# A change to a kernel

A Trainium2 kernel in Tile for eight cores. Each change is traced through the code before it is run; then its result is given, and at the end why.

## The inputs

From the reference program:

~~~python
kernel_name = 'mk_flamingo_gated_d1_seqx_r4_4439c9'
~~~

The reference program's inputs, by name, type and shape, before any split over the cores:

~~~text
x: bfloat16 [4, 512, 512]
ctx_2048: bfloat16 [4, 512, 512]
g_xattn: bfloat16 [1]
g_ffn: bfloat16 [1]
L0_ffn_Wa: bfloat16 [512, 1536]
L0_ffn_Wp: bfloat16 [512, 512]
L0_ffn_w_std: bfloat16 [16]
L0_ffn_w_rec: bfloat16 [16]
~~~

## The kernel

This version passes the check below.

~~~python
import contextlib
import functools
import numpy as np
import ml_dtypes
import concourse.bass as bass
from concourse import mybir
from concourse.libnrt import PhysicalAddress, get_dma_mask_from_physical, logical_to_physical_core_id
ALU = mybir.AluOpType
ACT = mybir.ActivationFunctionType
AX = mybir.AxisListType
BF = mybir.dt.bfloat16
F16 = mybir.dt.float16
F32 = mybir.dt.float32
I32 = mybir.dt.int32
I16 = mybir.dt.int16
POOL = mybir.EngineType.Pool
SP = mybir.EngineType.SP
SUM_LO, SUM_HI = 1e-28, 1e28
RND = float(1.5 * 2**30)
def input_shard_spec():
    return {
        "x": (("core_a", "core_b"), None, None),
        "ctx_2048": (("core_a", "core_b"), "hbm", None),
    }
def _const_table():
    t = np.zeros((128, 512), np.float32)
    p = np.arange(128)
    t[:, 0:128] = np.eye(128)
    t[:, 128:256] = p[:, None] <= p[None, :]
    for h in range(16):
        mine = p // 32 == h % 4
        t[h, 256:384] = mine & (p % 32 < 24)
        t[h, 384:512] = mine & (p % 32 >= 24)
    return t.astype(ml_dtypes.bfloat16)
def _half_table():
    t = np.zeros((2, 16, 10), np.float32)
    for m in range(2):
        for i in range(8):
            t[m, 8 * m + i, i // 4] = 1.0
            t[m, 8 * m + i, 2 + i] = 1.0
    return t.reshape(32, 10).astype(ml_dtypes.bfloat16)
@functools.cache
def _phys(logical, node):
    return logical_to_physical_core_id(logical, node, trn_type="TRN2")
@functools.cache
def _mask(a, b):
    return get_dma_mask_from_physical(a, b)
def _route(arm, r):
    lg = arm.logical
    dst = _phys(lg - lg % 8 + r, arm.node_id_4)
    pa = PhysicalAddress.from_phys(dst)
    m = _mask(arm.pa.phys, dst)
    return dict(pid=pa.pnc, routing_id=pa.rid, dma_engine_mask=m), bin(m).count("1")
def kernel(tc, ins, outs):
    nc = tc.nc
    v, s, g, pe = nc.vector, nc.scalar, nc.gpsimd, nc.tensor
    out = outs[0]
    ctab = nc.inline_tensor(_const_table(), name="ctab")
    htab = nc.inline_tensor(_half_table(), name="htab")
    s.preload_act_table_set("natural_log_exp_and_others")
    h = nc.sync.snap(nc.sync.partition_id() % 2)
    with tc.sbuf_pool(name="sb", bufs=1) as sb, tc.psum_pool(name="ps", bufs=1) as ps:
        def psA(dt=F32, shape=(128, 512)):
            return ps.tile(list(shape), dt, tag="A", bufs=6, name="A")
        def psO(dt, shape):
            return ps.tile(list(shape), dt, tag="O", bufs=2, name="O")
        def T(shape, dt, name):
            return sb.tile(list(shape), dt, name=name)
        wqr = T([128, 2, 4, 256], BF, "wqr")
        xnr = [T([128, 2, 4, 128], BF, f"xnr{a}") for a in range(2)]
        xr = T([128, 2, 2, 256], BF, "xr")
        yr = [T([128, 2, 2, 256], BF, "yrA"), T([128, 2, 2, 128], BF, "yrC"), T([128, 2, 2, 128], BF, "yrD")]
        ev01 = [T([128, 8, 256], BF, f"ev{t}") for t in range(2)]
        ev = [[T([128, 2, 256], BF, f"ev{t}{b}") for b in range(4)] for t in (2, 3)]
        flags = T([1, 8, 32], F32, "flags")
        cb = T([128, 512], BF, "cb")
        hs = T([16, 10], BF, "hs")
        xt = T([128, 2, 512], BF, "xt")
        ct = T([128, 2, 512], BF, "ct")
        wqk = T([128, 4, 2, 192], BF, "wqk")
        wlo = T([128, 4, 2, 64], BF, "wlo")
        wv = T([128, 4, 256], BF, "wv")
        wp = T([128, 4, 256], BF, "wp")
        gg = T([128, 2], BF, "gg")
        wsr = T([16, 2], BF, "wsr")
        c_in = ins["ctx_2048"][0].rearrange("(j p) d -> j p d", p=128)
        x_in = ins["x"][0].rearrange("(a two p) d -> two a p d", two=2, p=128)
        wa_in = ins["L0_ffn_Wa"].rearrange("(k p) c -> p k c", p=128)
        for j in range(2):
            s.dma_start(out=ct[:, j], in_=c_in[j])
        s.dma_start(out=cb[:], in_=ctab[:])
        for a in range(2):
            nc.sync.dma_start(out=xt[:, a], in_=x_in[bass.ds(h, 1), a][0])
        nc.sync.dma_start(out=gg[:, 0:1], in_=ins["g_xattn"][:].unsqueeze(0).to_broadcast([128, 1]))
        nc.sync.dma_start(out=gg[:, 1:2], in_=ins["g_ffn"][:].unsqueeze(0).to_broadcast([128, 1]))
        nc.sync.dma_start(out=wsr[:, 0:1], in_=ins["L0_ffn_w_std"][:].unsqueeze(1))
        nc.sync.dma_start(out=wsr[:, 1:2], in_=ins["L0_ffn_w_rec"][:].unsqueeze(1))
        nc.sync.dma_start(out=hs[:], in_=htab.rearrange("(h p) c -> h p c", h=2)[bass.ds(h, 1)][0])
        for i in range(2):
            nc.sync.dma_start(out=wlo[:, :, i], in_=wa_in[:, :, 1280 + 128 * i:1408 + 128 * i][:, :, bass.ds(h * 64, 64)])
        for i in range(2):
            nc.sync.dma_start(out=wqk[:, :, i], in_=wa_in[:, :, 384 * i:384 * i + 384][:, :, bass.ds(h * 192, 192)])
        nc.sync.dma_start(out=wv[:], in_=wa_in[:, :, 768:1280][:, :, bass.ds(h * 256, 256)])
        ident = cb[:, 0:128]
        cst = T([128, 4], F32, "cst")
        v.memset(cst[:, 1:2], 1e-5)
        VA = T([128, 4, 8, 33], BF, "VA")
        g.memset(VA[:, :, :, 32:33], 1.0)
        tg = T([128, 2], F32, "tg")
        tg1 = T([128, 1], F32, "tg1")
        with tc.collective(
            replica_groups=[list(range(8))], sems=18,
            shared_outs=[wqr[:], flags[:], xr[:], *[t[:] for t in (*xnr, *yr, *ev01, *ev[0], *ev[1])]],
        ) as cc:
            def send(parts, engines=(POOL,)):
                for arm in tc.SwitchCoreId(list(engines)):
                    k = arm.logical % 8
                    total = {}
                    for sem, dst, src, r, acq in parts(k & 1, k):
                        kw, inc = _route(arm, r)
                        cc.remote_dma(dst, src, remote_sem=cc.sems[sem], **kw)
                        total.setdefault(sem, [0, acq])[0] += inc
                    for sem, (inc, acq) in total.items():
                        cc.wait_inc(cc.sems[sem], inc, acquire=[acq])
            ms = contextlib.ExitStack()
            ms.enter_context(tc.manual_schedule(engines={mybir.EngineType.DVE, mybir.EngineType.Activation, mybir.EngineType.PE, POOL}))
            am = T([128, 8], BF, "am")
            am1 = T([8, 1], F32, "am1")
            amB = T([8, 128], BF, "amB")
            wq, wdq = (T([128, 4, 2], F32, n) for n in ("wq", "wdq"))
            wh = T([128, 4, 2, 128], F16, "wh")
            wo = T([128, 4, 2, 128], BF, "wo")
            st = T([128, 4, 6], F32, "st")
            mv = T([128, 2, 2], F32, "mv")
            nm = T([128, 2], F32, "nm")
            rs = T([128, 2], F32, "rs")
            xm = T([128, 2, 512], F32, "xm")
            ax, xs, xq, xdq = (T([128, 2, 4], F32, n) for n in ("ax", "xs", "xq", "xdq"))
            xh = T([128, 2, 512], F16, "xh")
            xb = T([128, 2, 512], BF, "xb")
            u16 = T([16, 1], F32, "u16")
            uB = T([16, 128], BF, "uB")
            u8 = T([128, 8], F32, "u8")
            wc = T([16, 2], F32, "wc")
            r16 = T([16, 2, 2], BF, "r16")
            qs = T([128, 2], F32, "qs")
            wh8 = T([128, 4, 2, 8, 32], BF, "wh8")
            df = T([128, 4, 8, 8], F32, "df")
            b4 = lambda ap: ap.rearrange("p (b c) -> p b c", b=4)
            f4 = lambda ap: ap.rearrange("p k j c -> p (k j) c")
            bc = lambda ap: ap.rearrange("p k j -> p (k j)").unsqueeze(2).to_broadcast([128, 4, 128])
            hd = lambda ap: ap.rearrange("p k (h d) -> p k h d", h=8)
            def busy(n):
                scr = psO(F32, (128, 512))
                for _ in range(n):
                    pe.matmul(scr[:], lhsT=ident, rhs=cb[:], start=True, stop=True)
            idle = [0]
            def warm(tile):
                n, flat = idle[0], tile[:]
                idle[0] = 0
                if len(flat.shape) > 2:
                    flat = flat.rearrange("p a b -> p (a b)") if len(flat.shape) == 3 else flat.rearrange("p a b c -> p (a b c)")
                w = flat.shape[1]
                while n >= 64:
                    c = min(w, n, 512)
                    if tile.dtype == BF:
                        c = 128
                        pe.transpose(flat[:, 0:128], cb[:, 128:256], ident)
                    else:
                        pe.matmul(flat[:, 0:c], lhsT=ident, rhs=cb[:, 0:c], start=True, stop=True)
                    n -= c
            def rnd(ap):
                w = ap.bitcast(I16)
                v.tensor_scalar(out=w, in0=w, scalar1=RND, scalar2=RND, op0=ALU.add, op1=ALU.subtract)
            def deq_x(eng, a):
                eng.tensor_tensor(out=b4(xb[:, a]), in0=b4(xh[:, a]), in1=xdq[:, a].unsqueeze(2).to_broadcast([128, 4, 128]), op=ALU.mult)
            def center(a):
                s.activation(out=xm[:, a], in_=xt[:, a], func=ACT.Identity, bias=nm[:, a:a + 1])
            def amax_x(a):
                v.tensor_reduce(out=ax[:, a], in_=b4(xm[:, a]), axis=AX.X, op=ALU.max, apply_absolute_value=True)
            g.tensor_scalar(out=u16[:], in0=wsr[:, 1:2], scalar1=0.1, scalar2=None, op0=ALU.is_gt)
            g.tensor_scalar(out=wc[:], in0=wsr[:], scalar1=1e-8, scalar2=None, op0=ALU.max)
            g.tensor_copy(out=uB[:], in_=u16[:].to_broadcast([16, 128]))
            for i in range(2):
                g.tensor_scalar(out=r16[:, i], in0=hs[:, 0:2], scalar1=wc[:, i:i + 1], scalar2=None, op0=ALU.mult)
            xqT = T([128, 2, 4, 128], BF, "xqT")
            x1 = T([128, 2, 512], BF, "x1")
            xn = T([128, 2, 512], BF, "xn")
            xno = T([128, 2, 4, 128], BF, "xno")
            st2 = T([128, 3, 6], F32, "st2")
            mv2 = T([128, 2, 2], F32, "mv2")
            rs2 = T([128, 2], F32, "rs2")
            nb = T([128, 1], F32, "nb")
            bank = {}
            def ctx_amax(j):
                v.tensor_reduce(out=am[:, 4 * j:4 * j + 4], in_=b4(ct[:, j]), axis=AX.X, op=ALU.max, apply_absolute_value=True)
            def turn_ctx(j):
                if j == 0:
                    bank["w"] = [psA(BF, (128, 2, 2, 128)) for _ in range(2)]
                for kb in range(4):
                    pe.transpose(bank["w"][kb // 2][:, kb % 2, j], ct[:, j, kb * 128:kb * 128 + 128], ident)
            def turn_amax():
                bank["am"] = amT = psA(BF, (8, 128))
                pe.transpose(amT[:], am[:], ident)
            def block_amax():
                v.tensor_reduce(out=am1[:], in_=bank["am"][:], axis=AX.X, op=ALU.max)
            def spread_amax():
                v.tensor_copy(out=amB[:], in_=am1[:].to_broadcast([8, 128]))
            def share_amax():
                bank["amP"] = amP = psA(F32, (128, 8))
                pe.matmul(amP[:], lhsT=amB[:], rhs=cb[0:8, 0:8], start=True, stop=True)
                busy(8)
            def ctx_dequant_scale():
                v.tensor_scalar(out=wdq[:].rearrange("p k j -> p j k"), in0=bank["amP"][:].rearrange("p (j k) -> p j k", j=2),
                                scalar1=1e-6, scalar2=256.0 / 448.0, op0=ALU.max, op1=ALU.mult)
            def ctx_quant_scale():
                v.reciprocal(out=wq[:], in_=wdq[:])
            def ctx_scale():
                v.tensor_tensor(out=f4(wh[:, 0:2]), in0=f4(bank["w"][0][:]), in1=bc(wq[:, 0:2]), op=ALU.mult)
            def ctx_scale_act(kb):
                for j in range(2):
                    s.activation(out=wh[:, kb, j], in_=bank["w"][1][:, kb - 2, j], func=ACT.Copy, scale=wq[:, kb, j:j + 1])
            def ctx_dequant(eng, kb):
                if eng == "POOL":
                    g.tensor_tensor(out=wo[:, kb], in0=wh[:, kb], in1=wdq[:, kb].unsqueeze(2).to_broadcast([128, 2, 128]), op=ALU.mult)
                else:
                    for j in range(2):
                        scaled(eng, wo[:, kb, j], wh[:, kb, j], wdq[:, kb, j:j + 1])
            def exchange_ctx():
                flat = wo[:].rearrange("p k j c -> p (k j c)")
                send(lambda m, k: [(0, wqr[:, m].rearrange("p k c -> p (k c)"), flat, r, wqr[:]) for r in (k ^ 1, k)])
            def load_wp():
                s.activation(out=wp[:, 0, 0:1], in_=wo[:, 3, 0, 0:1], func=ACT.Copy)
                nc.sync.dma_start(out=wp[:], in_=ins["L0_ffn_Wp"].rearrange("(k p) c -> p k c", p=128)[:, :, bass.ds(h * 256, 256)])
            def tanh_exp():
                s.activation(out=tg[:], in_=gg[:], func=ACT.Exp, scale=2.0)
            def tanh_add():
                v.tensor_scalar(out=tg[:], in0=tg[:], scalar1=1.0, scalar2=None, op0=ALU.add)
            def tanh_inv():
                v.reciprocal(out=tg[:], in_=tg[:])
            def tanh_end():
                v.tensor_scalar(out=tg[:], in0=tg[:], scalar1=-2.0, scalar2=1.0, op0=ALU.mult, op1=ALU.add)
            def tanh_scaled():
                v.tensor_scalar(out=tg1[:], in0=tg[:, 0:1], scalar1=256.0 / 448.0, scalar2=None, op0=ALU.mult)
            def swap_bits():
                bank["pu"] = pu = psO(F32, (128, 8))
                pe.matmul(pu[:], lhsT=uB[:], rhs=hs[:, 2:10], start=True, stop=True)
            def col_scales():
                bank["psc"] = psc = psO(F32, (128, 2))
                for i in range(2):
                    pe.matmul(psc[:], lhsT=cb[0:16, 256 + 128 * i:384 + 128 * i], rhs=r16[:, i], start=i == 0, stop=i == 1)
            def swap_bits_out():
                s.activation(out=u8[:], in_=bank["pu"][:], func=ACT.Copy)
            def col_scales_out():
                s.activation(out=qs[:], in_=bank["psc"][:], func=ACT.Copy, scale=float(1 / np.sqrt(32.0)))
            def head_weights():
                ql, kl = hd(wlo[:, :, 0]), hd(wlo[:, :, 1])
                ub = u8[:].unsqueeze(1).unsqueeze(3).to_broadcast([128, 4, 8, 8])
                g.tensor_tensor(out=df[:], in0=kl, in1=ql, op=ALU.subtract)
                g.tensor_copy(out=wh8[:, :, 0, :, 0:24], in_=hd(wqk[:, :, 0]))
                g.tensor_copy(out=wh8[:, :, 1, :, 0:24], in_=hd(wqk[:, :, 1]))
                g.tensor_tensor(out=df[:], in0=df[:], in1=ub, op=ALU.mult)
                for i in (1, 0):
                    g.tensor_tensor(out=wh8[:, :, i, :, 24:32], in0=(ql, kl)[i], in1=df[:], op=(ALU.add, ALU.subtract)[i])
            def stats(a):
                v.bn_stats(out=st[:, a], in_=xt[:, a])
            def moments(a):
                v.bn_aggr(out=mv[:, a], in_=st[:, a])
            def minus_mean(a):
                v.tensor_scalar(out=nm[:, a:a + 1], in0=mv[:, a, 0:1], scalar1=-1.0, scalar2=None, op0=ALU.mult)
            def rstd_ln(a):
                s.activation(out=rs[:, a:a + 1], in_=mv[:, a, 1:2], func=ACT.Ln, bias=cst[:, 1:2])
            def rstd_exp(a):
                s.activation(out=rs[:, a:a + 1], in_=rs[:, a:a + 1], func=ACT.Exp, scale=-0.5)
            def act_scale(a):
                v.tensor_scalar(out=xs[:, a], in0=ax[:, a], scalar1=rs[:, a:a + 1], scalar2=1e-4, op0=ALU.mult, op1=ALU.max)
            def act_inv(a):
                v.reciprocal(out=xq[:, a], in_=xs[:, a])
            def act_quant_scale(a):
                v.tensor_scalar(out=xq[:, a], in0=xq[:, a], scalar1=rs[:, a:a + 1], scalar2=448.0 / 256.0, op0=ALU.mult, op1=ALU.mult)
            def act_dequant_scale(a):
                v.tensor_scalar(out=xdq[:, a], in0=xs[:, a], scalar1=tg1[:], scalar2=None, op0=ALU.mult)
            def act_quant(a):
                v.tensor_tensor(out=b4(xh[:, a]), in0=b4(xm[:, a]), in1=xq[:, a].unsqueeze(2).to_broadcast([128, 4, 128]), op=ALU.mult)
            def turn_x(a, e):
                bank["x", a, e] = transposes(xb[:, a], e)
            def turn_x_out(eng, a, e):
                dst, src = xqT[:, a, 2 * e:2 * e + 2], bank["x", a, e][:]
                s.activation(out=dst, in_=src, func=ACT.Copy) if eng == "ACT" else v.tensor_copy(out=dst, in_=src)
            p1s = {}
            def start_x1(a):
                p1s[a] = [psA(F32, (128, 256)) for _ in range(2)] if a == 0 else [psA()]
                w = 512 // len(p1s[a])
                for b, p in enumerate(p1s[a]):
                    pe.matmul(p[:], lhsT=ident, rhs=xt[:, a, w * b:w * b + w], start=True, stop=False)
            def xattn(a, b):
                for kb in range(4):
                    pe.matmul(p1s[a][b][:], lhsT=xqT[:, a, kb], rhs=wqr[:, b, kb] if a == 0 else wqr[:, :, kb], start=False, stop=kb == 3)
            def stats2(a, b):
                v.bn_stats(out=st2[:, 2 * a + b], in_=p1s[a][b][:])
            def moments2(a):
                v.bn_aggr(out=mv2[:, a], in_=st2[:, 0:2] if a == 0 else st2[:, 2])
            def rstd2_ln(a):
                s.activation(out=rs2[:, a:a + 1], in_=mv2[:, a, 1:2], func=ACT.Ln, bias=cst[:, 1:2])
            def rstd2_exp(a):
                s.activation(out=rs2[:, a:a + 1], in_=rs2[:, a:a + 1], func=ACT.Exp, scale=-0.5)
            def shift2():
                v.tensor_scalar(out=nb[:], in0=mv2[:, 0, 0:1], scalar1=rs2[:, 0:1], scalar2=-1.0, op0=ALU.mult, op1=ALU.mult)
            def norm2(a, b):
                w = 512 // len(p1s[a])
                dst, src = xn[:, a, w * b:w * b + w], p1s[a][b][:]
                if b == 0:
                    v.tensor_scalar(out=dst, in0=src, scalar1=mv2[:, a, 0:1], scalar2=rs2[:, a:a + 1], op0=ALU.subtract, op1=ALU.mult)
                else:
                    s.activation(out=dst, in_=src, func=ACT.Identity, scale=rs2[:, a:a + 1], bias=nb[:])
            def x1_out(a, b):
                w = 512 // len(p1s[a])
                s.activation(out=x1[:, a, w * b:w * b + w], in_=p1s[a][b][:], func=ACT.Copy)
            def transposes(src, e):
                pt = psA(BF, (128, 2, 128))
                warm(pt)
                for kb in range(2):
                    pe.transpose(pt[:, kb], src[:, (2 * e + kb) * 128:(2 * e + kb) * 128 + 128], ident)
                return pt
            def turn2(a, e):
                bank["n", a, e] = transposes(xn[:, a], e)
            def turn2_out(eng, a, e):
                dst, src = xno[:, a, 2 * e:2 * e + 2], bank["n", a, e][:]
                s.activation(out=dst, in_=src, func=ACT.Copy) if eng == "ACT" else v.tensor_copy(out=dst, in_=src)
            def exchange_xn(a):
                fl = lambda ap: ap.rearrange("p k c -> p (k c)")
                send(lambda m, k: [(1 + a, fl(xnr[a][:, m]), fl(xno[:, a]), r, xnr[a][:]) for r in (k ^ 1, k)])
            KT = T([128, 2, 2, 256], BF, "KT")
            QT = T([128, 2, 2, 256], BF, "QT")
            def proj_qk(a, i, gi):
                bank["qk", a, i, gi] = pk = psA(F32, (128, 256))
                warm(pk)
                for kt in range(4):
                    pe.matmul(pk[:], lhsT=wh8[:, kt, i, 4 * gi:4 * gi + 4].rearrange("p h d -> p (h d)"),
                              rhs=xnr[a][:, :, kt], start=kt == 0, stop=kt == 3)
            def evac_qk(eng, a, i, gi):
                pk = bank.pop(("qk", a, i, gi))
                if i == 1:
                    dst = KT[:, a, gi]
                    s.activation(out=dst, in_=pk[:], func=ACT.Copy) if eng == "ACT" else v.tensor_copy(out=dst, in_=pk[:])
                else:
                    scaled(eng, QT[:, a, gi], pk[:], qs[:, gi:gi + 1])
            def scaled(eng, dst, src, by):
                if eng == "ACT":
                    s.activation(out=dst, in_=src, func=ACT.Copy, scale=by)
                else:
                    v.tensor_scalar(out=dst, in0=src, scalar1=by, scalar2=None, op0=ALU.mult)
            def proj_v(a, j):
                bank["v", a, j] = pv = psA(F32, (128, 256))
                warm(pv)
                for kt in range(4):
                    pe.matmul(pv[:], lhsT=xnr[a][:, j, kt], rhs=wv[:, kt], start=kt == 0, stop=kt == 3)
            def evac_v(eng, a, j):
                pv = bank.pop(("v", a, j))
                scaled(eng, VA[:, 2 * a + j, :, 0:32], pv[:].rearrange("p (h d) -> p h d", h=8), tg[:, 1:2])
            CH = [(0, 1), (2,), (3,)]
            NT = [2, 1, 1]
            yb = [T([128, 2, NT[c], 128], BF, f"yb{c}") for c in range(3)]
            yo = [T([128, NT[c], 2, 128], BF, f"yo{c}") for c in range(3)]
            RL = T([128, 32], F32, "RL")
            rl = [RL[:, a:b].rearrange("p (g t h) -> p g t h", g=2, h=4) for a, b in ((0, 16), (16, 24), (24, 32))]
            def blocks(c):
                col, runs, at = 0, [], {}
                for j in range(CH[c][-1] + 1):
                    t0 = max(j, CH[c][0])
                    runs.append((j, t0, col))
                    for t in range(t0, CH[c][-1] + 1):
                        at[j, t] = col
                        col += 128
                return runs, at, col
            steps = [(c, q) for c in range(3) for q in range(4)]
            probs = {}
            def scores(k):
                c, q = steps[k]
                runs, at, w = blocks(c)
                bank["s", k] = two = [psA(), psA()]
                warm(two[0])
                for j, t0, col in runs:
                    n_t = CH[c][-1] + 1 - t0
                    for e in range(2):
                        gi, hh = (2 * q + e) // 4, (2 * q + e) % 4
                        rows = slice(32 * hh, 32 * hh + 32)
                        pe.matmul(two[e][:, col:col + 128 * n_t], lhsT=KT[rows, j // 2, gi, 128 * (j % 2):128 * (j % 2) + 128],
                                  rhs=QT[rows, t0 // 2, gi, 128 * (t0 % 2):128 * (t0 % 2) + 128 * n_t],
                                  start=True, stop=True, tile_position=(32 * hh, 0))
            def expo(k, e):
                w = blocks(steps[k][0])[2]
                probs[k, e] = P = sb.tile([128, 512], BF, tag="P", bufs=24, name="P")
                s.activation(out=P[:, 0:w], in_=bank["s", k][e][:, 0:w], func=ACT.Exp)
            def mask(k, e):
                c, P = steps[k][0], probs[k, e]
                w = blocks(c)[2]
                dg = P[:, 0:w].rearrange("p (b c) -> p b c", c=128)
                dg = dg[:, 0:3:2] if c == 0 else dg[:, w // 128 - 1:w // 128]
                v.tensor_tensor(out=dg, in0=dg, in1=cb[:, 128:256].unsqueeze(1).to_broadcast([128, NT[c], 128]), op=ALU.mult)
            def pv(k, e):
                c, q = steps[k]
                n, P = 2 * q + e, probs.pop((k, e))
                gi, hh = n // 4, n % 4
                at = blocks(c)[1]
                if ("o", c, gi) not in bank:
                    bank["o", c, gi] = psO(F32, (128, NT[c], 4, 33))
                    warm(bank["o", c, gi])
                O = bank["o", c, gi]
                for i, t in enumerate(CH[c]):
                    for j in range(t + 1):
                        pe.matmul(O[:, i, hh], lhsT=P[:, at[j, t]:at[j, t] + 128], rhs=VA[:, j, n], start=j == 0, stop=j == t)
            def inverse(c, gi):
                v.reciprocal(out=rl[c][:, gi], in_=bank["o", c, gi][:, :, :, 32])
            def normalize(c, gi):
                v.tensor_tensor(out=yb[c][:, gi].rearrange("p t (h d) -> p t h d", h=4), in0=bank["o", c, gi][:, :, :, 0:32],
                                in1=rl[c][:, gi].unsqueeze(3).to_broadcast([128, NT[c], 4, 32]), op=ALU.mult)
            def turn_y(c, gi):
                bank["y", c, gi] = py = psO(BF, (128, NT[c], 128))
                warm(py)
                for i in range(NT[c]):
                    pe.transpose(py[:, i], yb[c][:, gi, i], ident)
            def y_out(eng, c, gi):
                src = bank["y", c, gi][:]
                s.activation(out=yo[c][:, :, gi], in_=src, func=ACT.Copy) if eng == "ACT" else v.tensor_copy(out=yo[c][:, :, gi], in_=src)
            def exchange_y(c):
                f = lambda ap: ap.rearrange("p a b -> p (a b)") if NT[c] == 1 else ap.rearrange("p a b -> p (a b)")
                src = yo[c][:].rearrange("p t g c -> p (t g c)")
                send(lambda m, k: [(4 + c, f(yr[c][:, m]), src, r, yr[c][:]) for r in (k ^ 1, k)])
            def project(t):
                c = max(t - 1, 0)
                y = yr[c][:].rearrange("p m a b -> p m (a b)").rearrange("p m (t g c) -> p m t g c", t=NT[c], g=2)
                bank["po", t] = po = psA(F32, (128, 256))
                warm(po)
                pe.matmul(po[:], lhsT=ident, rhs=xr[:, t // 2, t % 2], start=True, stop=False)
                for gi in range(4):
                    pe.matmul(po[:], lhsT=y[:, gi // 2, t - CH[c][0], gi % 2], rhs=wp[:, gi], start=False, stop=gi == 3)
            def slot(t, k):
                return ev01[t][:, k] if t < 2 else ev[t - 2][k // 2][:, k % 2]
            def result(eng, t):
                po = bank.pop(("po", t))
                if eng == "ACT":
                    s.activation(out=slot(t, 0), in_=po[:], func=ACT.Copy)
                elif eng == "DVE":
                    v.tensor_copy(out=slot(t, 0), in_=po[:])
                else:
                    v.tensor_copy(out=slot(t, 0)[:, 0:128], in_=po[:, 0:128])
                    s.activation(out=slot(t, 0)[:, 128:256], in_=po[:, 128:256], func=ACT.Copy)
            scrap = T([1, 4], BF, "scrap")
            def gather(t):
                for arm in tc.SwitchCoreId([POOL, SP]):
                    k = arm.logical % 8
                    inc = [bin(_mask(_phys(arm.logical - k + r, arm.node_id_4), _phys(arm.logical - k, arm.node_id_4))).count("1") for r in range(8)]
                    if k:
                        kw, _ = _route(arm, 0)
                        cc.remote_dma(slot(t, k), slot(t, 0), remote_sem=cc.sems[7 + t if t < 2 else 4 * t + 1 + k // 2], **kw)
                        for b in range(4):
                            nc.sync.dma_start(out=scrap[0:1, b:b + 1], in_=ctab[0:1, b:b + 1])
                    elif t < 2:
                        cc.wait_inc(cc.sems[7 + t], sum(inc[1:]), acquire=[ev01[t][:]])
                        for b in range(4):
                            nc.sync.dma_start(out=out[b, 128 * t:128 * t + 128], in_=ev01[t][:, 2 * b:2 * b + 2].rearrange("p m c -> p (m c)"))
                    else:
                        for b in range(4):
                            cc.wait_inc(cc.sems[4 * t + 1 + b], sum(inc[max(1, 2 * b):2 * b + 2]), acquire=[ev[t - 2][b][:]])
                            nc.sync.dma_start(out=out[b, 128 * t:128 * t + 128], in_=ev[t - 2][b][:].rearrange("p m c -> p (m c)"))
            def sums_flag():
                ok = T([128, 2, 32], BF, "ok")
                g.tensor_scalar(out=ok[:, 0], in0=RL[:], scalar1=SUM_LO, scalar2=None, op0=ALU.is_ge)
                g.tensor_scalar(out=ok[:, 1], in0=RL[:], scalar1=SUM_HI, scalar2=None, op0=ALU.is_le)
                good = psO(F32, (1, 32))
                for i in range(2):
                    pe.matmul(good[:], lhsT=VA[:, 0, 0, 32:33], rhs=ok[:, i], start=i == 0, stop=i == 1)
                fl = T([1, 32], F32, "fl")
                v.tensor_copy(out=fl[:], in_=good[:])
                inc = cc.remote_dma_broadcast_einops(flags[:], fl[:], remote_sem=cc.sems[17], repeat="R p f -> S p R f")
                cc.wait_inc(cc.sems[17], inc, acquire=[flags[:]])
            def recompute_if_unsafe():
                worst = T([1, 1], I32, "worst")
                v.tensor_reduce(out=worst[:], in_=flags[:].rearrange("p r f -> p (r f)"), axis=AX.X, op=ALU.min)
                n_ok = nc.values_load(worst[0:1, 0:1], min_val=0, max_val=256,
                                      skip_runtime_bounds_check_because="it is a count of at most 256 by construction")
                with tc.If(n_ok < 256):
                    exact_softmax()
            def exact_softmax():
                keep = T([128, 2, 128], F32, "keep")
                kp = psA(BF, (128, 128))
                pe.transpose(kp[:], cb[:, 128:256], ident)
                v.tensor_copy(out=keep[:, 0], in_=kp[:])
                v.tensor_scalar(out=keep[:, 1], in0=kp[:], scalar1=1.0, scalar2=3e38, op0=ALU.subtract, op1=ALU.mult)
                wpf = T([128, 4, 512], BF, "wpf")
                nc.sync.dma_start(out=wpf[:], in_=ins["L0_ffn_Wp"].rearrange("(k p) c -> p k c", p=128))
                yt = T([128, 4, 256], BF, "yt")
                mine_all = T([128, 4, 512], BF, "mine_all")
                every = T([128, 8, 2048], BF, "every")
                QK = T([128, 8, 2, 512], BF, "QK")
                own = T([128, 4], F32, "own")
                for i in range(4):
                    v.tensor_reduce(out=own[:, i:i + 1], in_=ident[:, 32 * i:32 * i + 32], axis=AX.X, op=ALU.max)
                halves = lambda ap: ap.rearrange("p (a c) -> p a c", a=2)
                for n in range(8):
                    v.tensor_scalar(out=halves(QK[:, n, 0]), in0=QT[:, :, n // 4], scalar1=own[:, n % 4:n % 4 + 1], scalar2=None, op0=ALU.mult)
                    v.tensor_copy(out=halves(QK[:, n, 1]), in_=KT[:, :, n // 4])
                qk = T([128, 2, 512], BF, "qk")
                vh = T([128, 4, 33], BF, "vh")
                yh = T([128, 4, 32], BF, "yh")
                Sm = T([128, 512], F32, "Sm")
                mx = T([128, 2], F32, "mx")
                Pt = T([128, 512], BF, "Pt")
                PT = T([128, 4, 128], BF, "PT")
                with tc.For_i(0, 8) as n:
                    v.tensor_copy(out=qk[:].rearrange("p i c -> p (i c)"), in_=QK[:].rearrange("p n i c -> p n (i c)")[:, bass.ds(n, 1)][:, 0])
                    v.tensor_copy(out=vh[:], in_=VA[:, :, bass.ds(n, 1)][:, :, 0])
                    for t in range(4):
                        w = 128 * t + 128
                        S = psA()
                        pe.matmul(S[:, 0:w], lhsT=qk[:, 0, 128 * t:w], rhs=qk[:, 1, 0:w], start=True, stop=True)
                        if t > 0:
                            v.tensor_copy(out=Sm[:, 0:128 * t], in_=S[:, 0:128 * t])
                        v.tensor_tensor(out=Sm[:, 128 * t:w], in0=S[:, 128 * t:w], in1=keep[:, 0], op=ALU.mult)
                        v.tensor_tensor(out=Sm[:, 128 * t:w], in0=Sm[:, 128 * t:w], in1=keep[:, 1], op=ALU.add)
                        v.tensor_reduce(out=mx[:, 0:1], in_=Sm[:, 0:w], axis=AX.X, op=ALU.max)
                        v.tensor_scalar(out=mx[:, 0:1], in0=mx[:, 0:1], scalar1=-1.0, scalar2=None, op0=ALU.mult)
                        s.activation(out=Pt[:, 0:w], in_=Sm[:, 0:w], func=ACT.Exp, bias=mx[:, 0:1])
                        tr = psA(BF, (128, 4, 128))
                        for j in range(t + 1):
                            pe.transpose(tr[:, j], Pt[:, 128 * j:128 * j + 128], ident)
                        v.tensor_copy(out=PT[:, 0:t + 1], in_=tr[:, 0:t + 1])
                        O = psO(F32, (128, 33))
                        for j in range(t + 1):
                            pe.matmul(O[:], lhsT=PT[:, j], rhs=vh[:, j], start=j == 0, stop=j == t)
                        v.reciprocal(out=mx[:, 1:2], in_=O[:, 32:33])
                        v.tensor_scalar(out=yh[:, t], in0=O[:, 0:32], scalar1=mx[:, 1:2], scalar2=None, op0=ALU.mult)
                    v.tensor_copy(out=yt[:].rearrange("p t (n d) -> p t n d", n=8)[:, :, bass.ds(n, 1)][:, :, 0], in_=yh[:])
                for gi in range(2):
                    py = psA(BF, (128, 4, 128))
                    for t in range(4):
                        pe.transpose(py[:, t], yt[:, t, 128 * gi:128 * gi + 128], ident)
                    v.tensor_copy(out=mine_all[:, gi], in_=py[:].rearrange("p t c -> p (t c)"))
                v.tensor_copy(out=mine_all[:, 2:4], in_=x1[:])
                with tc.collective(replica_groups=[list(range(8))], shared_outs=[every[:]], sems=1) as c2:
                    inc = c2.remote_dma_broadcast_einops(every[:], mine_all[:].rearrange("p a b -> p (a b)"),
                                                         remote_sem=c2.sems[0], repeat="R p f -> S p R f")
                    c2.wait_inc(c2.sems[0], inc, acquire=[every[:]])
                eb = T([128, 2, 4, 512], BF, "eb")
                o = T([128, 4, 512], BF, "o")
                with tc.For_i(0, 4) as b:
                    v.tensor_copy(out=eb[:].rearrange("p m a c -> p (m a c)"),
                                  in_=every[:].rearrange("p (b m) f -> p b (m f)", m=2)[:, bass.ds(b, 1)][:, 0])
                    for t in range(4):
                        po = psA()
                        for gi in range(4):
                            pe.matmul(po[:], lhsT=eb[:, gi // 2, gi % 2, 128 * t:128 * t + 128], rhs=wpf[:, gi],
                                      start=gi == 0, stop=gi == 3)
                        v.tensor_tensor(out=o[:, t], in0=po[:], in1=eb[:, t % 2, 2 + t // 2], op=ALU.add)
                    nc.sync.dma_start(out=out[bass.ds(b, 1)][0].rearrange("(t p) d -> p t d", p=128), in_=o[:])
            def exchange_x1():
                send(lambda m, k: [(3, xr[:, a, m], x1[:, a, 256 * (r & 1):256 * (r & 1) + 256], r, xr[:])
                                   for a in range(2) for r in (k ^ 1, k)])
            ctx_amax(0)
            ctx_amax(1)
            turn_ctx(0)
            stats(0)
            start_x1(0)
            turn_amax()
            turn_ctx(1)
            stats(1)
            start_x1(1)
            tanh_exp()
            moments(0)
            block_amax()
            rstd_ln(0)
            minus_mean(0)
            tanh_add()
            spread_amax()
            center(0)
            moments(1)
            tanh_inv()
            share_amax()
            minus_mean(1)
            tanh_end()
            ctx_dequant_scale()
            tanh_scaled()
            rstd_ln(1)
            ctx_quant_scale()
            amax_x(0)
            center(1)
            ctx_scale()
            rstd_exp(1)
            ctx_scale_act(2)
            amax_x(1)
            rstd_exp(0)
            ctx_scale_act(3)
            rnd(wh[:, 0:2])
            act_scale(0)
            rnd(wh[:, 3:4])
            ctx_dequant("POOL", 0)
            ctx_dequant("ACT", 1)
            act_inv(0)
            act_dequant_scale(0)
            col_scales()
            act_quant_scale(0)
            swap_bits()
            rnd(wh[:, 2:3])
            ctx_dequant("POOL", 3)
            act_quant(0)
            col_scales_out()
            ctx_dequant("ACT", 2)
            act_scale(1)
            rnd(xh[:, 0])
            swap_bits_out()
            busy(5)
            load_wp()
            exchange_ctx()
            head_weights()
            act_dequant_scale(1)
            deq_x(v, 0)
            act_inv(1)
            turn_x(0, 1)
            act_quant_scale(1)
            turn_x(0, 0)
            turn_x_out("ACT", 0, 1)
            act_quant(1)
            turn_x_out("ACT", 0, 0)
            xattn(0, 1)
            rnd(xh[:, 1])
            deq_x(v, 1)
            xattn(0, 0)
            stats2(0, 1)
            turn_x(1, 0)
            turn_x(1, 1)
            stats2(0, 0)
            turn_x_out("ACT", 1, 1)
            turn_x_out("DVE", 1, 0)
            moments2(0)
            xattn(1, 0)
            rstd2_ln(0)
            rstd2_exp(0)
            shift2()
            norm2(0, 0)
            norm2(0, 1)
            stats2(1, 0)
            idle[0] = 222
            turn2(0, 0)
            x1_out(0, 0)
            turn2(0, 1)
            turn2_out("ACT", 0, 0)
            turn2_out("DVE", 0, 1)
            x1_out(0, 1)
            moments2(1)
            exchange_xn(0)
            rstd2_ln(1)
            rstd2_exp(1)
            norm2(1, 0)
            idle[0] = 2094
            proj_qk(0, 0, 1)
            x1_out(1, 0)
            proj_qk(0, 1, 0)
            evac_qk("ACT", 0, 0, 1)
            exchange_x1()
            proj_qk(0, 1, 1)
            evac_qk("DVE", 0, 1, 0)
            proj_qk(0, 0, 0)
            evac_qk("DVE", 0, 1, 1)
            turn2(1, 0)
            turn2(1, 1)
            evac_qk("DVE", 0, 0, 0)
            scores(2)
            turn2_out("ACT", 1, 1)
            turn2_out("DVE", 1, 0)
            proj_v(0, 0)
            expo(2, 0)
            exchange_xn(1)
            scores(3)
            expo(2, 1)
            mask(2, 0)
            scores(0)
            evac_v("DVE", 0, 0)
            expo(3, 0)
            proj_v(0, 1)
            mask(2, 1)
            expo(0, 0)
            mask(3, 0)
            scores(1)
            expo(3, 1)
            evac_v("DVE", 0, 1)
            proj_qk(1, 0, 0)
            expo(1, 0)
            mask(0, 0)
            mask(3, 1)
            pv(2, 0)
            expo(1, 1)
            pv(3, 0)
            pv(0, 0)
            evac_qk("DVE", 1, 0, 0)
            pv(2, 1)
            proj_qk(1, 1, 1)
            expo(0, 1)
            mask(1, 0)
            mask(1, 1)
            proj_qk(1, 0, 1)
            mask(0, 1)
            evac_qk("ACT", 1, 1, 1)
            pv(0, 1)
            pv(1, 0)
            pv(1, 1)
            evac_qk("DVE", 1, 0, 1)
            pv(3, 1)
            proj_v(1, 0)
            inverse(0, 1)
            inverse(0, 0)
            normalize(0, 1)
            scores(11)
            evac_v("ACT", 1, 0)
            normalize(0, 0)
            scores(10)
            expo(11, 0)
            turn_y(0, 0)
            scores(7)
            expo(10, 0)
            y_out("DVE", 0, 0)
            turn_y(0, 1)
            mask(11, 0)
            proj_v(1, 1)
            expo(7, 1)
            y_out("DVE", 0, 1)
            mask(10, 0)
            expo(10, 1)
            proj_qk(1, 1, 0)
            exchange_y(0)
            mask(7, 1)
            evac_v("DVE", 1, 1)
            expo(11, 1)
            scores(6)
            mask(10, 1)
            evac_qk("DVE", 1, 1, 0)
            pv(10, 0)
            expo(7, 0)
            pv(10, 1)
            mask(11, 1)
            pv(11, 0)
            scores(8)
            expo(6, 1)
            mask(7, 0)
            pv(11, 1)
            expo(6, 0)
            scores(9)
            mask(6, 1)
            inverse(2, 1)
            expo(8, 1)
            project(1)
            mask(6, 0)
            normalize(2, 1)
            expo(9, 0)
            mask(8, 1)
            project(0)
            expo(8, 0)
            result("DVE", 1)
            mask(9, 0)
            expo(9, 1)
            gather(1)
            turn_y(2, 1)
            mask(8, 0)
            scores(5)
            result("DVE", 0)
            y_out("ACT", 2, 1)
            pv(8, 0)
            mask(9, 1)
            pv(8, 1)
            expo(5, 0)
            pv(9, 0)
            scores(4)
            expo(5, 1)
            pv(9, 1)
            mask(5, 0)
            pv(6, 0)
            pv(7, 0)
            expo(4, 0)
            gather(0)
            pv(6, 1)
            inverse(2, 0)
            pv(7, 1)
            mask(5, 1)
            normalize(2, 0)
            expo(4, 1)
            inverse(1, 1)
            mask(4, 0)
            idle[0] = 292
            turn_y(2, 0)
            normalize(1, 1)
            mask(4, 1)
            idle[0] = 145
            pv(4, 0)
            y_out("DVE", 2, 0)
            pv(5, 0)
            pv(4, 1)
            turn_y(1, 1)
            exchange_y(2)
            pv(5, 1)
            y_out("ACT", 1, 1)
            inverse(1, 0)
            normalize(1, 0)
            idle[0] = 739
            turn_y(1, 0)
            y_out("DVE", 1, 0)
            project(3)
            exchange_y(1)
            result("ACT", 3)
            gather(3)
            idle[0] = 606
            project(2)
            result("ACT", 2)
            gather(2)
            sums_flag()
            ms.close()
        recompute_if_unsafe()
~~~

## The check

Each version is built for the chip and then run in the instruction-level simulator with its race detector on. The run must end, and the outputs must be finite and agree with the reference within bounds. A version can fail by a data race, a semaphore race, a deadlock, NaN or inf, wrong values, a read of memory that it has not written, or a refusal by the build. The simulator fills memory that was never written with NaN and refuses most reads of bytes that still belong to an earlier tile. Tile gives a tile its slot at its first write; tiles of one tag take their slots in the order in which the code first writes them, while other ready work may be reordered; a deadlock over slots is found when the kernel is built.

## Change 1, to the kernel above

~~~diff
--- before.py
+++ after.py
@@ -72,6 +72,7 @@
         yr = [T([128, 2, 2, 256], BF, "yrA"), T([128, 2, 2, 128], BF, "yrC"), T([128, 2, 2, 128], BF, "yrD")]
         ev01 = [T([128, 8, 256], BF, f"ev{t}") for t in range(2)]
         ev = [[T([128, 2, 256], BF, f"ev{t}{b}") for b in range(4)] for t in (2, 3)]
+        scrap2 = T([128, 2], BF, "scrap2")
         flags = T([1, 8, 32], F32, "flags")
         cb = T([128, 512], BF, "cb")
         hs = T([16, 10], BF, "hs")
@@ -109,8 +110,8 @@
         tg = T([128, 2], F32, "tg")
         tg1 = T([128, 1], F32, "tg1")
         with tc.collective(
-            replica_groups=[list(range(8))], sems=18,
-            shared_outs=[wqr[:], flags[:], xr[:], *[t[:] for t in (*xnr, *yr, *ev01, *ev[0], *ev[1])]],
+            replica_groups=[list(range(8))], sems=19,
+            shared_outs=[scrap2[:], wqr[:], flags[:], xr[:], *[t[:] for t in (*xnr, *yr, *ev01, *ev[0], *ev[1])]],
         ) as cc:
             def send(parts, engines=(POOL,)):
                 for arm in tc.SwitchCoreId(list(engines)):
@@ -456,11 +457,15 @@
                         cc.remote_dma(slot(t, k), slot(t, 0), remote_sem=cc.sems[7 + t if t < 2 else 4 * t + 1 + k // 2], **kw)
                         for b in range(4):
                             nc.sync.dma_start(out=scrap[0:1, b:b + 1], in_=ctab[0:1, b:b + 1])
-                    elif t < 2:
+                    if k == 0:
+                        kw, _ = _route(arm, 0)
+                        cc.remote_dma(scrap2[:], slot(t, 0)[:, 0:2], remote_sem=cc.sems[18], **kw)
+                        cc.wait_inc(cc.sems[18], _route(arm, 0)[1], acquire=[scrap2[:]])
+                    if k == 0 and t < 2:
                         cc.wait_inc(cc.sems[7 + t], sum(inc[1:]), acquire=[ev01[t][:]])
                         for b in range(4):
                             nc.sync.dma_start(out=out[b, 128 * t:128 * t + 128], in_=ev01[t][:, 2 * b:2 * b + 2].rearrange("p m c -> p (m c)"))
-                    else:
+                    elif k == 0:
                         for b in range(4):
                             cc.wait_inc(cc.sems[4 * t + 1 + b], sum(inc[max(1, 2 * b):2 * b + 2]), acquire=[ev[t - 2][b][:]])
                             nc.sync.dma_start(out=out[b, 128 * t:128 * t + 128], in_=ev[t - 2][b][:].rearrange("p m c -> p (m c)"))
~~~

### Trace

1. The diff, hunk by hunk.
 - Hunk 1 adds an SBUF tile `scrap2`, [128, 2] bf16, 4 bytes per partition, in pool `sb`, under its own name.
 - Hunk 2 raises `sems=18` to `sems=19`, so index 18 becomes legal, and puts `scrap2[:]` first in `shared_outs`.
 - Hunk 3 changes `gather(t)`. In the arm with k = 0 it adds a remote DMA from `slot(t, 0)[:, 0:2]` to `scrap2[:]` on `cc.sems[18]` with the route to r = 0, then a `wait_inc` on that semaphore. It also turns the `elif t < 2` / `else` chain into `if k == 0 and t < 2` / `elif k == 0`. No PSUM bank is touched.

2. Control flow of the rewritten chain. For k = 3, t = 1, the first `if k` sends to core 0 and issues four scrap loads; `if k == 0`, `if k == 0 and t < 2` and `elif k == 0` are all false. For k = 0, t = 1, the new self-send runs, then the `t < 2` branch. For k = 0, t = 3, the self-send runs, then the `elif` branch. Every core does its former work in its former order, and only k = 0 gains calls. No peer can fall into the output branch, because both conditions contain `k == 0`.

3. Semaphore indices. The existing ones are 0 (ctx), 1 and 2 (xn), 3 (x1), 4 to 6 (y), 7 and 8 (gather of t = 0, 1), 4·2+1 to 4·2+4 = 9 to 12 (t = 2), 13 to 16 (t = 3), and 17 (flags). Index 18 is used by no other line. With `sems=19` it is in range. The Trainium skill's overview page gives 256 hardware semaphores per NeuronCore; some of them are reserved, but one more is no evident space problem.

4. Operand shapes. `slot(1, 0)` is `ev01[1][:, 0]`, [128, 256]; its `[:, 0:2]` is [128, 2] bf16 and matches `scrap2[:]`. `slot(2, 0)` is `ev[0][0][:, 0]`, also [128, 256], so the slice matches there too. Partitions come from dim 0 on both sides, there is no cast, and both ends are in SBUF. A run of 4 bytes per partition is below the size for line rate, which costs time and not correctness.

5. Route to itself. `_route(arm, 0)` for k = 0 computes `lg - lg % 8 + 0`, which is the core itself. Is a remote DMA to the sending core already covered by the same mask arithmetic? `send` iterates `for r in (k ^ 1, k)`, so every core sends to itself through `_route` and adds `bin(m).count("1")` to the awaited total. The new wait takes the same second return value, `_route(arm, 0)[1]`. The amount posted and the amount awaited per call are therefore equal.

6. Who writes the source? `result("DVE", 1)` precedes `gather(1)`, `result("DVE", 0)` precedes `gather(0)`, `result("ACT", 3)` precedes `gather(3)`, and `result("ACT", 2)` precedes `gather(2)`. Each writes `slot(t, 0)` whole, columns 0 to 255, in the core's own tile. The DMA's source is a tracked tile access, so Tile adds the wait on DVE or ACT. The peers already read the same view in `cc.remote_dma(slot(t, k), slot(t, 0), ...)`. No unwritten byte is read.

7. Does the new read collide with arrivals? Peers write `slot(t, 1)` to `slot(t, 7)`, for t < 2 at other 256-column blocks of `ev01[t]`. For t = 2, `ev[0][0]` holds slots 0 and 1; the peer with k = 1 writes block 1 and the new read covers columns 0 and 1 of block 0. The bytes are disjoint. The later `acquire=[ev01[t][:]]` counts as a write of the whole tile, but it follows the completion wait on semaphore 18, which can only be met once the self-send has landed and so has read its source.

8. Four sends into one `scrap2`. In program order: gather(1), gather(0), gather(3), gather(2). Can the second write overlap the first? The DMA page warns that two DMAs on one engine or queue are unordered, and names the completion semaphore as the order available. Between each pair stands `cc.wait_inc(cc.sems[18], ..., acquire=[scrap2[:]])`. In `send`, with `engines=(POOL,)`, both `remote_dma` and `wait_inc` must run on POOL; `gather` uses the same calls with POOL among its engines. POOL's program order then places the second issue after the first wait. Nothing reads `scrap2`, so no reader can race.

9. Reuse of semaphore 18. This is the one new habit: every other index is awaited at most once per core, this one four times on core 0. Let n be the mask's popcount. With waits relative to earlier ones, they need n, 2n, 3n, 4n; increments total n after the first send, 2n after the second. While the wait for n is pending only the first send's n increments exist, since the second is issued after it. No foreign increment can satisfy it: core 0 alone names index 18. If instead the wait consumed the count, the value would run n, 0, n, 0 with the same order.

10. Could the bookkeeping of `wait_inc` lose count between separate `SwitchCoreId` blocks? Within one switch, every arm calls `wait_inc` on the same index in `send`, so the count is not simply summed across arms. How an arm's count is carried from one switch to the next is not in the printed lines. If it were forgotten, the second wait would already be met by the first send's n. The name and the single-arm use point to a carried count, but the printed lines do not settle it.

11. Deadlock. Core 0's POOL now waits in `gather(1)` for its own send, which needs only `result("DVE", 1)`, already queued before it. Right afterwards the old wait on `sems[8]` asks for seven peers, a stronger condition. No peer needs anything from core 0 after that point that the new wait holds back further. No cycle appears.

12. Balance of the arms. Peers issue one remote DMA and four SP loads per gather. Core 0 formerly issued none and four SP stores, and now issues one and four. The arms are more alike than before. SBUF growth is one small tile, so a space sum is not needed.

13. Weighing. No certain fault was found. Output bytes come from the same sources with the same waits, and an extra wait only delays them. The riskiest new access is the repeated write of `scrap2` on a reused semaphore, closed by the `wait_inc` on index 18 that follows each send on POOL. The remaining doubt is the carried count of step 10. The forecast is a pass.

Verdict before the run: it passes the check (chance of passing: 70 in 100).

### Result

The version failed with a data race.

~~~text
concourse.bass_interp.WorkerRaceCondition: Worker process crashed during simulation: 1 (exit code 1)
Worker 1 raised bass_rust.RaceCondition: Multi-core race on scrap2_120: prior op issued by core 0, current op issued by core 0 (detected on core 0)
WRITE(scrap2_120) without proper synchronization with prior op WRITE(scrap2_120) that updates collective_18_88 to 16, but this WRITE only waited on collective_18_88 >= 0.
Prior Instruction I-9390 :  PL RemoteDMAHostgenTriggerAnt wait:S[monotonic_255]>=R[Pool_monotonic_255_cnt] out=[dt.bfloat16@scrap2_120_set:[[2, 128], [1, 2]]] in=[dt.bfloat16@ev1_111_set:[[2048, 128], [1, 2]]] local_sem_update=SyncUpdate(sync_type='semaphore', id=133, ant_name='DMAHOSTGEN1_88', update_mode='sem-add-imm', update_value=16, update_reg=None) dma_engine_masks=[65535] alu_ops=[0] n_srcs=[1] n_dsts=[1] dst_core_ids=[4] dst_routing_ids=[0] dst_write_sems=[119] dst_write_sem_names=['collective_18_88'] src_core_ids=[256] src_read_sems=[256] src_read_sem_names=['']  layer=timed_kernel
Current Instruction I-12132 :  PL RemoteDMAHostgenTriggerAnt wait:S[monotonic_255]>=R[Pool_monotonic_255_cnt] out=[dt.bfloat16@scrap2_120_set:[[2, 128], [1, 2]]] in=[dt.bfloat16@ev0_110_set:[[2048, 128], [1, 2]]] local_sem_update=SyncUpdate(sync_type='semaphore', id=134, ant_name='DMAHOSTGEN2_88', update_mode='sem-add-imm', update_value=16, update_reg=None) dma_engine_masks=[65535] alu_ops=[0] n_srcs=[1] n_dsts=[1] dst_core_ids=[4] dst_routing_ids=[0] dst_write_sems=[119] dst_write_sem_names=['collective_18_88'] src_core_ids=[256] src_read_sems=[256] src_read_sem_names=['']  layer=timed_kernel
Prior Instruction Traceback:
File "kernel.py", line 766, in kernel
gather(1)
File "kernel.py", line 462, in gather
cc.remote_dma(scrap2[:], slot(t, 0)[:, 0:2], remote_sem=cc.sems[18], **kw)
~~~

## Trying a fix

The message names two writes of `scrap2_120`, both issued by core 0 to itself: I-9390, from `gather(1)`, raises `collective_18_88` to 16; I-12132, reading `ev0_110` and so from `gather(0)`, waited only for 0. The printed traceback covers the prior one. `cc.wait_inc` as called here holds no engine: it makes later local accesses of its `acquire=` buffers wait. The destination of `cc.remote_dma` here counts as a remote buffer, so the added `cc.remote_dma(scrap2[:], ...)`, run once per `gather`, never waits for the previous landing. POOL order gives issue order only. A repair must order the four writes or give each its own bytes; separate bytes on index 18 would leave its counts mixed. One tile and one semaphore per t cure both, as the result slots already do. No other index carries two rounds.

~~~diff
--- before.py
+++ after.py
@@ -73,5 +73,5 @@
         ev01 = [T([128, 8, 256], BF, f"ev{t}") for t in range(2)]
         ev = [[T([128, 2, 256], BF, f"ev{t}{b}") for b in range(4)] for t in (2, 3)]
-        scrap2 = T([128, 2], BF, "scrap2")
+        scrap2 = [T([128, 2], BF, f"scrap2{t}") for t in range(4)]
         flags = T([1, 8, 32], F32, "flags")
         cb = T([128, 512], BF, "cb")
@@ -111,6 +111,6 @@
         tg1 = T([128, 1], F32, "tg1")
         with tc.collective(
-            replica_groups=[list(range(8))], sems=19,
-            shared_outs=[scrap2[:], wqr[:], flags[:], xr[:], *[t[:] for t in (*xnr, *yr, *ev01, *ev[0], *ev[1])]],
+            replica_groups=[list(range(8))], sems=22,
+            shared_outs=[wqr[:], flags[:], xr[:], *[t[:] for t in (*scrap2, *xnr, *yr, *ev01, *ev[0], *ev[1])]],
         ) as cc:
             def send(parts, engines=(POOL,)):
@@ -460,6 +460,6 @@
                     if k == 0:
                         kw, _ = _route(arm, 0)
-                        cc.remote_dma(scrap2[:], slot(t, 0)[:, 0:2], remote_sem=cc.sems[18], **kw)
-                        cc.wait_inc(cc.sems[18], _route(arm, 0)[1], acquire=[scrap2[:]])
+                        cc.remote_dma(scrap2[t][:], slot(t, 0)[:, 0:2], remote_sem=cc.sems[18 + t], **kw)
+                        cc.wait_inc(cc.sems[18 + t], _route(arm, 0)[1], acquire=[scrap2[t][:]])
                     if k == 0 and t < 2:
                         cc.wait_inc(cc.sems[7 + t], sum(inc[1:]), acquire=[ev01[t][:]])
~~~

Each self-send now writes a tile and raises a semaphore that no other send touches, so no pair of writes needs an order and no round's 16 can stand in for another's. The indices 18 to 21 fit `sems=22`, and `gather` runs once for each t. The three further tiles and semaphores are small against SBUF and the 256 semaphores on the core, of which some are reserved. What remains is a fault in the self-send of `slot(t, 0)` that the first race hid; its source is written once, which makes that unlikely. Chance of passing: 88 in 100.

The patched version passed the check.

The run confirms that a tile and a semaphore per t remove the race; it was not run on a chip. All four self-sends stay, still unordered, so the patch cures the fault and gives up only the shared destination and index. That one index "would leave its counts mixed" needed no cure here: no printed line reads `scrap2` after any one count.

## Why change 1 failed

The deciding rule is that of `wait_inc`, settled from the tools' source: by default it declares a count for this core's later local accesses of the `acquire=` buffers and executes nothing. The destination of a `cc.remote_dma` as printed here is outside that, even when sender and owner are one core. Before the change no two sends wrote the same bytes, so no such order was needed.

On a chip the outputs would not suffer, because no line reads `scrap2` and the counts still add up to 64, so only the checker objects.

The trace in hindsight. Step 8 met the exact pair and closed it wrongly: "POOL's program order then places the second issue after the first wait." It assumed that `wait_inc` is an instruction holding Pool. The printed call has no `block_collective=True`. The printed kernel also gave a sign: in `send` and `gather` every remote destination byte is written once per run (`wqr[:, m]`, `xnr[a][:, m]`, `xr[:, a, m]`, `yr[c][:, m]`, `slot(t, k)`), so none of those lines relied on ordering two sends into one place.

Four other steps rest on the same mistake. Step 9 says the second send "is issued after" the pending wait. Step 11 has Pool waiting in `gather(1)`. Step 7 orders a later acquire behind that wait, though its disjoint columns stand without it. Step 13 names the repeated write of `scrap2` as the riskiest access and again calls it closed by the `wait_inc` on index 18.

Step 10 raised another doubt, a count lost on the reused index 18. The message reports a data race and not that, and the patched version announces each of the indices 18 to 21 once, so its pass does not test the doubt.

To carry over. When a change sends remotely more than once into the same bytes, check what orders the later send after the earlier one's landing: a default `wait_inc` with `acquire=` orders this core's local accesses of that buffer, and a `cc.remote_dma` destination as printed here is not one.
